# A change to a kernel

A Trainium2 kernel in raw Bass. Each change is traced through the code before it is run; then its result is given, and at the end why.

## The inputs

From the reference program:

~~~python
kernel_name = 'mk_xattn_ffn_d1_seqx_r4_91c804'
~~~

The reference program's inputs, by name, type and shape:

~~~text
x: float32 [4, 1024, 256]
ctx_1024: float32 [4, 77, 256]
mask_SxS2_ik0: int32 [1024, 77]
L0_xattn_Wq: float32 [256, 256]
L0_xattn_bq: float32 [256]
L0_xattn_Wk: float32 [256, 256]
L0_xattn_bk: float32 [256]
L0_xattn_Wv: float32 [256, 256]
L0_xattn_bv: float32 [256]
L0_xattn_Wo: float32 [256, 256]
L0_xattn_bo: float32 [256]
L0_ffn_gate_weight: float32 [32, 256]
L0_ffn_e_score_correction_bias: float32 [32]
L0_ffn_experts_gate_up: float32 [32, 256, 256]
L0_ffn_experts_down: float32 [32, 256, 128]
L0_ffn_shared_gate_w: float32 [256, 256]
L0_ffn_shared_up_w: float32 [256, 256]
L0_ffn_shared_down_w: float32 [256, 256]
~~~

## The kernel

This version passes the check below. Parts that the changes do not touch are left out, as marked.

~~~python
import concourse.bass as bass
from concourse import mybir
from contextlib import ExitStack
import itertools
import numpy as np
B, S, D = 4, 1024, 256
C, H, DH = 77, 16, 16
E, I, TOPK = 32, 128, 6
NG, GS, TOPG = 8, 4, 4
SI = 256
P = 128
KT = D // P
NT = B * S // P
SB = S // P
ROUTE_SCALE = 2.5
EPS = 1e-5
HC = H * C
NCH = -(-HC // P)
PV = DH + 1
HCOLS = 4 * C
MASKED = -float(2 ** 60)
REGION = B * S + P
SHARE = B * S // P
TAKEN, FIRST_TAKEN = -3.0e38, 3.0e38
ROWS = P + E * REGION
NTB = -(-((B * S * TOPK + E * (P - 1)) // P) // 16) * 16
RX = 12
# ... lines 28 to 40 stand in the diff
    return min(P * c // C, H - 3)
CONST = {}
def _const_layout():
    at = 0
    for name, n in (("ident", P), ("submask", 2), ("vmask", NCH * 3), ("half_neg", E), ("ones", P),
                    ("iota", E), ("regcol", 2), ("third", 3), ("tri", P), ("rep", HCOLS),
                    ("shares", E), ("step", 2 * NT + 2)):
        CONST[name] = (at, at + n)
        at += n
    return at
NCONST = _const_layout()
NFIRST = CONST["iota"][0]
def constants():
    c = np.zeros((P, NCONST + NTB), np.float32)
# ... lines 55 to 68 left out
    c[:, NCONST:] = np.arange(NTB)[None] + 1
# ... lines 70 to 72 left out
    put("ones", 1.0)
    put("rep", p == np.arange(HCOLS)[None] % C)
    put("shares", np.where(p < (REGION - P * SHARE) // SHARE, 2 * SHARE, SHARE) * np.arange(E)[None]
        + np.where(p < P // (2 * SHARE), 2 * SHARE, 0))
# ... lines 77 to 82 left out
def build(nc, x, mask, wq, wk, wv, wo, bqk, bvo, ctx_t, gate_w, gate_b, egu, edn, sgu, sdn, const_in, ids_in, out):
    fp32, bf16, i32, u32 = mybir.dt.float32, mybir.dt.bfloat16, mybir.dt.int32, mybir.dt.uint32
    ALU, ACT, AX = mybir.AluOpType, mybir.ActivationFunctionType, mybir.AxisListType
    rows = nc.dram_tensor("rows", (ROWS, D), fp32, kind="Internal").ap()
    yrows = nc.dram_tensor("yrows", (NTB * P, D), fp32, kind="Internal").ap()
    tabd = nc.dram_tensor("tabd", (5, E, NT), fp32, kind="Internal").ap()
    with ExitStack() as ctx:
        def sb(name, shape, dt=fp32):
            return ctx.enter_context(nc.sbuf_tensor(name, shape, dt))
        S_ = {}
        def sem(name):
            S_[name] = ctx.enter_context(nc.semaphore(name))
            return S_[name]
# ... lines 96 to 112 left out
        work = sb("work", [P, WORK])
# ... lines 114 to 124 left out
        gtop = sb("gtop", [P, 8])
        gleft = sb("gleft", [P, NG + 8 - TOPG])
        masked = sb("masked", [P, E + 8 - TOPK])
        etop = sb("etop", [P, 8])
        eleft = sb("eleft", [P, E + 8 - TOPK])
        sel = sb("sel", [P, NT, E], bf16)
        selcum = sb("selcum", [P, E], bf16)
        wsel = sb("wsel", [P, NT, E])
        wnorm = sb("wnorm", [P, 3, NT])
        place = sb("place", [P, E, NT])
        stepb = sb("stepb", [P, 2 * NT + 2], bf16)
        regionb = sb("regionb", [P, E], bf16)
# ... lines 137 to 143 stand in the diff
            v = base[:, at:at + n]
            names = "abcd"[:len(shape) - 1]
            if len(shape) > 2:
                v = v.rearrange("p (%s) -> p %s" % (" ".join(names), " ".join(names)),
                                **{k: d for k, d in zip(names[1:], shape[2:])})
            return v, at + n
        wk_sb, at = carve(wdn, 0, [P, KT, D])
        wv_sb, at = carve(wdn, at, [P, KT, D])
        ctxT, at = carve(wdn, at, [P, KT, B * C])
        vrows, at = carve(wdn, at, [P, B, D])
        bv_row, at = carve(wdn, at, [P, D])
        gb_row, at = carve(wdn, at, [P, E])
        bo_f, at = carve(wdn, at, [P, D])
        bo_r, at = carve(wdn, at, [P, D])
        bo_s, at = carve(wdn, at, [P, D])
        assert at <= E * D
        maskw = wgu[:, 0:S].bitcast(i32)
        bo_p = wgu[:, S:S + 3 * P]
        x1w = wdn[:, (E - NX) * D:]
        at = 0
        for shape in ([P, 2, D],) * 6 + ([P, 2, NCH * P], [P, NCH, P], [P, 4, D], [P, KT, D], [P, KT, D], [P, KT, E],
                      [P, 2, B, 2 * C], [P, B, NCH, 3, PV], [P, S // 2], [P, HCOLS // 2]):
            v_, at = carve(work, at, shape)
# ... lines 167 to 169 left out
        jrow = spare1.rearrange("p a d -> p (a d)")[:, 0:NTB]
        hold = spare1.rearrange("p a d -> p (a d)")[:, NTB:2 * D]
# ... lines 172 to 185 left out
        xe, at = carve(work, 0, [P, RX, D])
        xeT, at = carve(work, at, [P, 2, 2 * D])
        act, at = carve(work, at, [P, 2, 2 * I])
        hid, at = carve(work, at, [P, 2, 2 * I])
        eqk, at = carve(work, at, [P, TOPK, E])
        wst0, at = carve(work, at, [P, 2, 2 * KT * I])
        slotw, at = carve(work, at, [P, 2, 8])
        outb, at = carve(work, at, [P, 3, D])
        wst1a, at = carve(work, at, [P, 2 * KT * I])
        spare = work[:, at:at + 304]
        assert at <= 12 * 256 + 2 * NCH * P + NCH * P + 4 * D
        yg, yg_end = carve(work, 12 * 256 + 3 * NCH * P + 4 * D, [P, RG, D])
        bcA = yg[:, 0:4, :].rearrange("p a (e t) -> p (a e) t", t=NT)
        bcB = yg[:, 4:8, :].rearrange("p a (e t) -> p (a e) t", t=NT)
        ye, at = carve(work, yg_end, [P, YP, 2 * D])
        wst1b, at = carve(work, at, [P, 2 * KT * I])
        assert at <= WORK
        wst = [[wst0[:, 0, :], wst0[:, 1, :]], [wst1a, wst1b]]
        oh, at = carve(work, 12 * 256, [P, E * NT // P, NTB])
        begun, at = carve(work, at, [P, NT + 1])
        begun_i, at = carve(work, at, [P, NT + 1])
        fresh, at = carve(work, at, [P, NT])
        tab, at = carve(work, at, [P, 6 * NT])
        moved, at = carve(work, at, [P, 2 * NT + 2])
        slot, at = carve(work, at, [P, 2 * NT])
        odd, at = carve(work, at, [P, NT])
        odd_i, at = carve(work, at, [P, NT])
# ... lines 213 to 219 stand in the diff
        sc_ps = ctx.enter_context(nc.psum_tensor("sc_ps", [P, 4, 512], fp32))
        xT_ps = bank[1][:, 0:D].rearrange("p (k n) -> p k n", k=KT)
        q_ps = bank[1][:, 0:D]
        pT_ps = [bank[3], bank[2], bank[0]]
        pv_ps = bank[3][:, 0:H * PV]
        oT_ps = bank[0][:, 0:D]
        y_ps = bank[0][:, 0:D]
        x2T_ps = bank[2][:, 0:D].rearrange("p (k n) -> p k n", k=KT)
        lg_ps = bank[2][:, 0:E]
        rk_ps = bank[1][:, 0:E]
        gate_ps = sc_ps[:, 0, 0:SI]
        up_ps = sc_ps[:, 0, SI:2 * SI]
        dn_ps = sc_ps[:, 1, 0:D]
# ... lines 233 to 238 stand in the diff
        for name in ("ld_const ld_k ld_v ld_q ld_o ld_egu ld_edn ld_mask k_ps kbd_ready v_ps vrows vchunk_ps vbd_ready "
                     "top_ends bo_parts mask_ready repb_ready pad_ready probs_zero wg_free stats1_ready "
                     "gap mean1_ready norm1_ready tmp_ready var1_ready rstd1_ready "
                     "xn xT_ps xnT q_ps qT scores score_max0 score_max1 score_sub0 score_sub probs pT_ps0 pT_ps1 pT_ps2 pT0 pT1 pT2 pv o_rcp o "
                     "oT_ps oT y_ps x1 stats2 mv2 var2 rstd2 xn2 x2T_ps xn2T logits gate_exp "
                     "gate_add score sfc group expert sel rank place dest selcum "
                     "cum_ps fresh pos_ps sch tab tab_st tab_ld bc_ld named sch_ps table yaddr dest2 "
                     "ld_s up_ps th hidt dn_ps sbase ldn base wnorm "
                     "xeT_ps xeT gu_ps act hid laid0 laid1 ye_ps ye slotw part").split():
            sem(name)
# ... lines 249 to 254 stand in the diff
        out_sts = [sem(f"out_st{i}") for i in range(3)]
        def need(eng, name, t, per=1):
            eng.wait_ge(S_[name], (t + 1) * per)
        def freed(eng, name, t, ring, per=1):
            if isinstance(t, int) and t < ring:
                return
            eng.wait_ge(S_[name], (t - (ring - 1)) * per)
        def stored(eng, m, s):
            if s:
                eng.wait_ge(scat[m], s * 16 * TOPK)
        def read_out(eng, name, t, ahead):
            n = t + ahead + 1
            if not isinstance(n, int):
                eng.wait_ge(S_[name], n)
            elif n > 0:
                eng.wait_ge(S_[name], min(n, NT))
        def const(name):
            lo, hi = CONST[name]
            return cst[:, lo:hi]
# ... lines 274 to 280 left out
                step(tile)
        def at_tile(tile, lag, stage):
            got = tile(lag)
            if got is not None:
                stage(*got)
        def over_pairs(step):
            for n in range(-1, NPR + 2):
                def tile(lag, n=n):
                    i = n - lag
                    return (i, i % UB, i // UB) if 0 <= i < NPR else None
                step(tile, n)
        def load_table(engine, row, j, n, top):
            _, got = nc.values_load_multi_w_load_instructions(
# ... lines 294 to 299 stand in the diff
        def _(sp):
            for k in range(KT):
                sp.dma_start(ctxT[:, k, :].rearrange("p (b c) -> p b c", b=B),
                             ctx_t[:, k * P:(k + 1) * P, :].rearrange("b p c -> p b c")).then_inc(S_["ld_k"], 16)
            sp.dma_start(cst[:, 0:NFIRST], const_in[:, 0:NFIRST]).then_inc(S_["ld_const"], 16)
            for s in range(SB):
                sp.dma_start(store[:, s * B * D:(s + 1) * B * D].rearrange("p (b d) -> p b d", b=B),
                             x[:, s * P:(s + 1) * P, :].rearrange("b p d -> p b d")).then_inc(ld_x[s], 16)
                if s == 0:
                    sp.dma_start(cst[:, NFIRST:NCONST], const_in[:, NFIRST:NCONST]).then_inc(S_["ld_mask"], 16)
                    sp.dma_start(maskw[0:C, :], mask).then_inc(S_["ld_mask"], 16)
            sp.dma_start(jrow, const_in[:, NCONST:NCONST + NTB]).then_inc(S_["ld_s"], 16)
            need(sp, "pad_ready", 0)
            sp.dma_start(wsgu[:, :, :], sgu.rearrange("(k p) n -> p k n", p=P)).then_inc(S_["ld_s"], 16)
            sp.dma_start(wsdn[:, :, :], sdn.rearrange("(k p) n -> p k n", p=P)).then_inc(S_["ld_s"], 16)
            def ld_down(e0):
                sp.dma_start(wdn[:, e0 * D:(e0 + 4) * D].rearrange("p (e n) -> p e n", e=4),
                             edn[e0:e0 + 4].rearrange("e p n -> p e n")).then_inc(S_["ld_edn"], 16)
            def ld_experts(t, m, s):
                need(sp, "x1", t)
                if t == 0:
                    need(sp, "wg_free", 0)
                if t < E // 2:
                    e0 = 2 * t
                    sp.dma_start(wgu[:, e0 * 512:(e0 + 2) * 512].rearrange("p (e k n) -> p e k n", e=2, k=KT),
                                 egu[e0:e0 + 2].rearrange("e (k p) n -> p e k n", p=P)).then_inc(S_["ld_egu"], 16)
                elif t == E // 2 + (E - NX) // 4:
                    need(sp, "sbase", TS - 1)
                    ld_down(E - B)
                elif t < E // 2 + (E - NX) // 4:
                    if t == E // 2:
                        sp.wait_ge(S_["kbd_ready"], 2)
                        need(sp, "vbd_ready", 0, B + NCH)
                        sp.wait_ge(S_["bo_parts"], 9)
                    ld_down(4 * t - 2 * E)
            ahead = rows[0:E * REGION, :].rearrange("(e r) d -> r e d", r=REGION)
            def st_pads(t, m, s):
                if t >= NT - E // 4:
# ... lines 338 to 346 stand in the diff
                ld_down(E - NX + 4 * i)
            ld_behind(0)
            need(sp, "tab", 0)
            sp.dma_start(tabd.rearrange("q e t -> e q t"),
                         tab[0:E, NT:6 * NT].rearrange("e (q t) -> e q t", q=5)).then_inc(S_["tab_st"], 16)
            need(sp, "tab_st", 0, 16)
            sp.dma_start(pc[:, :, :], tabd[0:2].rearrange("q e t -> q (e t)").rearrange("q (p c) -> p q c", p=P)
                         ).then_inc(S_["tab_ld"], 16)
            for i in range(1, (NPL - 4) // 2):
# ... lines 356 to 361 stand in the diff
            starts = {}
            def ld_tile(j):
                if j % UB == 0:
                    for i, r in enumerate(load_table(mybir.EngineType.SP, 2, j, UB, ROWS - P)):
                        starts[j + i] = r
                if j >= RX:
                    need(sp, "xeT_ps", (j - RX) // 2)
                sp.dma_start(xe[:, j % RX, :], rows[bass.ds(starts.pop(j), P), :]).then_inc(ld_xe[j % RX], 16)
            def st_rows(i):
                need(sp, "ye", i)
                if i >= YP:
                    sp.wait_ge(y_st[i % YP], 16 * (i // YP))
                sp.dma_start(yrows[2 * i * P:2 * (i + 1) * P, :].rearrange("(p w) d -> p (w d)", w=2),
                             ye[:, i % YP, :]).then_inc(y_st[i % YP], 16)
            def st_out(t):
                need(sp, "part", t, TOPK)
                b, s = t % B, t // B
                sp.dma_start(out[b, s * P:(s + 1) * P, :], outb[:, t % 3, :]).then_inc(out_sts[t % 3], 16)
            def ld_bc(q, to):
                sp.dma_start(to.rearrange("p e t -> p (e t)"), tabd[q:q + 1].rearrange("q e t -> q (e t)").broadcast_to([P, E * NT])
# ... lines 382 to 387 left out
            need(sp, "base", NPL - 1)
            ld_bc(2, bcA)
            ld_bc(4, bcB)
            for n in range(OUT0 + NT * TOPK // 2):
                if n == 3:
                    need(sp, "yaddr", 1)
                    ld_bc(3, bcB)
                if n < NPR:
                    st_rows(n)
                    for j in (2 * n + RX, 2 * n + RX + 1):
                        if j < NTB:
# ... lines 399 to 402 left out
            for i in range(3):
                sp.wait_ge(out_sts[i], 16 * len(range(i, NT, 3)))
        @block.gpsimd
        def _(pool):
            pool.memset(padrow[:, :], 0.0).then_inc(S_["pad_ready"], 1)
# ... lines 408 to 412 left out
            def inverse_part(i):
                mine = slice(PARTS[i], PARTS[i + 1])
                need(pool, "var1_ready", i)
                pool.tensor_tensor(rstd1[:, mine], tmp1[:, 0, mine], const("half_neg")[:, 0:PARTS[i + 1] - PARTS[i]],
# ... lines 417 to 439 left out
            def inverse_std(t0, t1):
                def stage(t, m, s):
                    if not t0 <= t < t1:
                        return
                    need(pool, "var2", t)
                    freed(pool, "xn2", t, 2)
                    pool.tensor_tensor(rstd2[:, m % 2:m % 2 + 1], var2[:, m % 2:m % 2 + 1], const("half_neg")[:, 0:1],
                                       ALU.pow).then_inc(S_["rstd2"], 1)
                return stage
            def step(tile):
                at_tile(tile, 3, scatter(0))
                at_tile(tile, 0, inverse_std(NT - 2, NT))
                at_tile(tile, 3, scatter(1))
# ... lines 453 to 469 stand in the diff
                        gap(spare)
                    pool.indirect_dma_start(yg[:, g % RG, :], None, yrows[0:2 * n * P, :],
# ... lines 472 to 477 stand in the diff
        def _(a):
            a.dma_start(wk_sb[:, :, :], wk.rearrange("(k p) n -> p k n", p=P)).then_inc(S_["ld_k"], 16)
            a.dma_start(bias_qk[:, :], bqk).then_inc(S_["ld_k"], 16)
            a.dma_start(wv_sb[:, :, :], wv.rearrange("(k p) n -> p k n", p=P)).then_inc(S_["ld_v"], 16)
            a.dma_start(bv_row[0:1, :], bvo[0:1, :]).then_inc(S_["ld_v"], 16)
            a.dma_start(wq_sb[:, :, :], wq.rearrange("(k p) n -> p k n", p=P)).then_inc(S_["ld_q"], 16)
            for i in range(3):
                a.dma_start(bo_f[i:i + 1, :], bvo[1:2, :]).then_inc(S_["ld_o"], 16)
            for dst, src in ((wo_sb, wo), (wg_sb, gate_w)):
                a.dma_start(dst[:, :, :], src.rearrange("(k p) n -> p k n", p=P)).then_inc(S_["ld_o"], 16)
            a.dma_start(gbias[:, :], gate_b.rearrange("(a n) -> a n", a=1).broadcast_to([P, E])).then_inc(S_["ld_o"], 16)
            def ev_v(pair):
                def stage(t, m, s):
                    if t == 0:
                        need(a, "v_ps", 2 * pair + 1)
                        a.activation(vrows[0:C, 2 * pair:2 * pair + 2, :].rearrange("p b d -> p (b d)"),
                                     bank[2 + pair][0:C, :], ACT.Copy).then_inc(S_["vrows"], 1)
# ... lines 495 to 512 left out
            def exps(t, m, s):
                need(a, "score_sub", t)
                a.activation(probs[:, m % 2, 0:HC], probs[:, m % 2, 0:HC], ACT.Exp,
                             scale=float(DH) ** -0.5).then_inc(S_["probs"], 1)
# ... lines 517 to 525 left out
                need(a, "oT_ps", t)
                freed(a, "y_ps", t, 2)
                a.activation(oT[:, m % 2, :], oT_ps, ACT.Copy).then_inc(S_["oT"], 1)
            def ev_x2T(t, m, s):
                need(a, "x2T_ps", t)
                a.activation(store[:, t * D:(t + 1) * D].rearrange("p (k n) -> p k n", k=KT), x2T_ps,
                             ACT.Copy).then_inc(S_["xn2T"], 1)
            def half_tanh(t, m, s):
                need(a, "up_ps", t)
                a.activation(store[:, t * D:(t + 1) * D], gate_ps, ACT.Tanh, scale=0.5).then_inc(S_["th"], 1)
            def gate_exp(t, m, s):
                need(a, "logits", t)
                freed(a, "gate_add", t, 2)
# ... lines 539 to 548 stand in the diff
                at_tile(tile, -1, ev_xT)
                at_tile(tile, -1, ev_v(0))
                at_tile(tile, -1, ev_v(1))
                at_tile(tile, 2, ev_oT)
                at_tile(tile, 1, ev_pT(0))
            over_tiles(step)
            for one in scat:
                a.wait_ge(one, 16 * TOPK * NT // 4)
            a.wait_ge(S_["ld_egu"], 16 * (E // 2))
            a.wait_ge(S_["table"], 2)
            def ev_xeT(i, m, q):
                need(a, "xeT_ps", i)
# ... lines 561 to 568 left out
            def lay_weights(i, m, q):
                if m == 0:
                    for w, e in enumerate(load_table(mybir.EngineType.Activation, 0, 2 * i, 2 * UB, E - 1)):
# ... lines 572 to 577 left out
            def ev_ye(i, m, q):
# ... lines 579 to 581 left out
                if i >= YP:
                    a.wait_ge(y_st[i % YP], 16 * (i // YP))
                a.activation(ye[:, i % YP, :], ps8[6 + m % 2], ACT.Copy).then_inc(S_["ye"], 1)
# ... lines 585 to 591 left out
        def _(pe):
            mm = nc.tensor.matmul
            ident = const("ident")
            pe.wait_ge(S_["ld_k"], 64)
            for h in range(2):
                for k in range(KT):
                    last = mm(ps8[4 + h][:, 0:B * C], wk_sb[:, k, h * P:(h + 1) * P], ctxT[:, k, :],
                              start=k == 0, stop=k == KT - 1)
            last.then_inc(S_["k_ps"], 1)
            ones_row = const("ones")[0:1, :]
            pe.wait_ge(S_["ld_const"], 16)
            def v_row(b):
                to = bank[2 + b // 2][0:C, b % 2 * D:(b % 2 + 1) * D]
                for k in range(KT):
                    mm(to, ctxT[:, k, b * C:(b + 1) * C], wv_sb[:, k, :], start=k == 0, stop=False)
                mm(to, ones_row[:, 0:C], bv_row[0:1, :], start=False, stop=True).then_inc(S_["v_ps"], 1)
# ... lines 608 to 613 left out
            def v_chunks(c0, c1):
                def stage(t, m, s):
# ... lines 616 to 619 left out
                    for c in range(c0, c1):
# ... lines 621 to 623 left out
                        mm(vchunk[c].rearrange("p (b n) -> p b n", b=B), const("rep")[0:C, off:off + P],
# ... lines 625 to 636 left out
            def q_proj(t, m, s):
# ... lines 638 to 641 left out
                for h in range(2):
                    for k in range(KT):
                        last = mm(q_ps[:, h * P:(h + 1) * P], wq_sb[:, k, h * P:(h + 1) * P],
                                  xnT[:, m % 2, k * P:(k + 1) * P], start=k == 0, stop=k == KT - 1)
                last.then_inc(S_["q_ps"], 1)
            def qk(t, m, s):
# ... lines 648 to 657 left out
                for r in range(4):
                    mm(sc_ps[:, r, 0:HCOLS], maskb[:, bass.ds(s * P, P)], repb[:, :], start=True, stop=False,
                       skip_group_check=True)
                for h in range(2):
                    for r in range(4):
                        last = mm(sc_ps[:, r, h * 2 * C:(h + 1) * 2 * C],
# ... lines 664 to 687 left out
            def pv(f):
                def stage(t, m, s):
# ... lines 690 to 692 left out
                    for c in range(4 * f, min(4 * f + 4, NCH)):
                        n0 = chunk_head(c) * PV
                        last = mm(pv_ps[:, n0:n0 + 3 * PV], pT[:, c, :], vbd[:, m, c, :, :].rearrange("p a b -> p (a b)"),
# ... lines 696 to 706 left out
            def o_proj(t, m, s):
# ... lines 708 to 712 left out
                for k in range(KT):
                    mm(y_ps, oT[:, m % 2, k * P:(k + 1) * P], wo_sb[:, k, :], start=k == 0, stop=False)
                mm(y_ps, onesb[0:3, :], bo3[:, :], start=False, stop=True).then_inc(S_["y_ps"], 1)
# ... lines 716 to 723 left out
            def gate(t, m, s):
                need(pe, "xn2T", t)
                read_out(pe, "xn2T", t, 0)
                for k in range(KT):
                    last = mm(lg_ps, store[:, t * D + k * P:t * D + (k + 1) * P], wg_sb[:, k, :], start=k == 0,
                              stop=k == KT - 1)
                last.then_inc(S_["logits"], 1)
            def rank(t, m, s):
# ... lines 732 to 736 left out
                mm(rk_ps, trib[:, :], sel[:, t, :], start=True, stop=False)
                mm(rk_ps, onesb[:, :], regionb[:, :], start=False, stop=False)
                mm(rk_ps, onesb[:, :], selcum[:, :], start=False, stop=True).then_inc(S_["rank"], 1)
            def up(t, m, s):
# ... lines 741 to 745 left out
                for g in range(2):
                    for h in range(2):
                        for k in range(KT):
                            last = mm((gate_ps, up_ps)[g][:, h * P:(h + 1) * P],
# ... lines 750 to 752 left out
            def dn(t, m, s):
# ... lines 754 to 757 left out
                for k in range(KT):
                    last = mm(dn_ps, store[:, t * D + k * P:t * D + (k + 1) * P], wsdn[:, k, :], start=k == 0,
                              stop=k == KT - 1)
                last.then_inc(S_["dn_ps"], 1)
            def late_down(p):
# ... lines 763 to 768 left out
                for t in (t0, t0 + 1):
                    for k in range(KT):
                        last = mm(late_ps(p)[:, (t - t0) * D:(t - t0 + 1) * D],
# ... lines 772 to 780 left out
            def count_chosen(t0, t1):
                for t in range(t0, t1):
                    last = mm(cum_ps, sel[:, t, :], stepb[:, NT - t:2 * NT + 1 - t], start=t == 0, stop=t == NT - 1)
# ... lines 784 to 805 left out
                at_tile(tile, 4, late_downs)
                at_tile(tile, 2, o_proj)
                at_tile(tile, 3, tr_x2)
                at_tile(tile, 0, v_chunks(6, NCH))
                at_tile(tile, 4, up)
                at_tile(tile, 5, dn)
                at_tile(tile, 4, count_early)
                at_tile(tile, 1, pv(0))
                at_tile(tile, 1, pv(1))
                at_tile(tile, 1, pv(2))
                at_tile(tile, 4, rank)
                at_tile(tile, 0, late_first)
                at_tile(tile, 0, later_tr_p)
# ... lines 819 to 824 stand in the diff
            def lay_table():
                for c in range(E * NT // P):
                    need(pe, "named", c)
                    last = mm(sch_ps, const("ones")[:, 0:1], oh[:, c, :], start=c == 0, stop=c == E * NT // P - 1)
                last.then_inc(S_["sch_ps"], 1)
            count_chosen(NT - 2, NT)
            late_down(4)
            number_blocks()
            for p in range(5, NPL):
                if p == NPL - 3:
                    lay_table()
                late_down(p)
            pe.wait_ge(S_["table"], 2)
# ... lines 838 to 847 left out
            def gate_up(i, m, q):
                if m == 0:
                    for w, e in enumerate(load_table(mybir.EngineType.PE, 0, 2 * i, 2 * UB, E - 1)):
# ... lines 851 to 853 left out
                for w in range(2):
                    need(pe, f"laid{w}", i)
                    for g in range(2):
                        for k in range(KT):
                            last = mm(ps8[2 + m % 2][:, (2 * w + g) * P:(2 * w + g + 1) * P],
# ... lines 859 to 861 left out
            def down(i, m, q):
# ... lines 863 to 866 left out
                for w in range(2):
                    e = expert.pop(2 * i + w)
                    last = mm(ps8[6 + m % 2][:, w * D:(w + 1) * D], hid[:, m % 2, w * P:(w + 1) * P],
# ... lines 870 to 877 left out
        def _(v):
            tt, ts, red = v.tensor_tensor, v.tensor_scalar, v.tensor_reduce
# ... lines 880 to 888 left out
            def x_variance(half):
                h = slice(PARTS[half], PARTS[half + 1])
                need(v, "stats1_ready", half)
                tt(mean1[:, h], me[:, h], mo[:, h], ALU.add).then_inc(S_["mean1_ready"], 1)
                tt(tmp1[:, 0, h], me[:, h], mo[:, h], ALU.subtract).then_inc(S_["tmp_ready"], 1)
                tt(tmp1[:, 1, h], ve[:, h], vo[:, h], ALU.add).then_inc(S_["tmp_ready"], 1)
                v.wait_ge(S_["tmp_ready"], 4 * half + 2)
                tt(tmp1[:, 0, h], tmp1[:, 0, h], tmp1[:, 0, h], ALU.mult).then_inc(S_["tmp_ready"], 1)
                ts(tmp1[:, 1, h], tmp1[:, 1, h], 1.0 / D, EPS, ALU.mult, ALU.add).then_inc(S_["tmp_ready"], 1)
                v.wait_ge(S_["mean1_ready"], 2 * half + 1)
                ts(mean1[:, h], mean1[:, h], 0.5, None, ALU.mult).then_inc(S_["mean1_ready"], 1)
                v.wait_ge(S_["tmp_ready"], 4 * half + 4)
                v.scalar_tensor_tensor(tmp1[:, 0, h], tmp1[:, 0, h], 0.25, tmp1[:, 1, h], ALU.mult,
                                       ALU.add).then_inc(S_["var1_ready"], 1)
# ... lines 903 to 909 left out
            vm = const("vmask").rearrange("p (c j) -> p c j", c=NCH)
# ... lines 911 to 914 left out
            third = const("third")
            steps = (lambda: v.tensor_copy(hi, f),
# ... lines 917 to 920 left out
                     lambda: ts(acc3, hi, third[0:3, 0:1], None, ALU.mult),
                     lambda: v.scalar_tensor_tensor(acc3, mid, third[0:3, 1:2], acc3, ALU.mult, ALU.add),
                     lambda: v.scalar_tensor_tensor(acc3, lo, third[0:3, 2:3], acc3, ALU.mult, ALU.add),
# ... lines 924 to 928 left out
            for h in range(2):
                for sub in range(2):
                    last = ts(kbd[:, h, :, sub * C:(sub + 1) * C],
                              ps8[4 + h][:, 0:B * C].rearrange("p (b c) -> p b c", b=B),
                              bias_qk[:, 2 + h:3 + h], const("submask")[:, sub:sub + 1], ALU.add, ALU.mult)
# ... lines 934 to 936 left out
            v.tensor_copy(repb[:, :], const("rep")[0:C, :]).then_inc(S_["repb_ready"], 1)
            v.tensor_copy(trib[:, :], const("tri")).then_inc(S_["repb_ready"], 1)
            v.tensor_copy(onesb[:, :], const("ones")).then_inc(S_["repb_ready"], 1)
            v.tensor_copy(regionb[:, :], const("shares")).then_inc(S_["repb_ready"], 1)
            v.tensor_copy(stepb[:, :], const("step")).then_inc(S_["repb_ready"], 1)
            ts(maskb[:, :], maskw[0:C, :], 0.0, MASKED, ALU.is_equal, ALU.mult).then_inc(S_["mask_ready"], 1)
# ... lines 943 to 945 left out
            def late_values(t, m, s):
                if t:
                    return
                for c in range(NCH):
                    if c % 2 == 0:
                        need(v, "vchunk_ps", c + 1)
                    tt(vbd[:, :, c, :, 0:DH], vchunk[c].rearrange("p (b j d) -> p b j d", b=B, j=3),
                       vm[:, c, :].unsqueeze(1).unsqueeze(3).broadcast_to([P, B, 3, DH]), ALU.mult).then_inc(S_["vbd_ready"], 1)
                x_shift(1)
            def late_bias(t, m, s):
# ... lines 956 to 959 left out
                for i, one in enumerate(steps):
                    one().then_inc(S_["bo_parts"], 1)
# ... lines 962 to 984 left out
            def shift(half):
                def stage(t, m, s):
# ... lines 987 to 989 left out
                    last = tt(probs[:, m % 2, 0:HC].rearrange("p (r h c) -> p r h c", r=4, h=4)[:, 2 * half:2 * half + 2],
                              four(half), mx4[:, 2 * half:2 * half + 2, :].unsqueeze(3).broadcast_to([P, 2, 4, C]),
# ... lines 992 to 998 left out
            def normalise(t, m, s):
                need(v, "o_rcp", t)
                freed(v, "oT_ps", t, 2)
                tt(o[:, m % 2, :].rearrange("p (h n) -> p h n", h=H), pvv[:, :, 0:DH],
                   rsum[:, :].unsqueeze(2).broadcast_to([P, H, DH]), ALU.mult).then_inc(S_["o"], 1)
            def residual(t, m, s):
# ... lines 1005 to 1007 left out
                tt(x1_at(t), y_ps, store[:, bass.ds(t * D, D)], ALU.add).then_inc(S_["x1"], 1)
# ... lines 1009 to 1014 left out
            def x1_var_eps(t, m, s):
                need(v, "mv2", t)
                freed(v, "rstd2", t, 2)
                ts(var2[:, m % 2:m % 2 + 1], mv2[:, m % 2, 1:2], EPS, None, ALU.add).then_inc(S_["var2"], 1)
            def norm2(t, m, s):
                need(v, "rstd2", t)
                stored(v, m, s)
                ts(rowb[:, m, 0:D], x1_at(t), mv2[:, m % 2, 0:1], rstd2[:, m % 2:m % 2 + 1],
                   ALU.subtract, ALU.mult).then_inc(S_["xn2"], 1)
            iota = const("iota")
            def gate_add(t, m, s):
                need(v, "gate_exp", t)
                ts(gsum[:, :], gexp[:, m % 2, :], 1.0, None, ALU.add).then_inc(S_["gate_add"], 1)
# ... lines 1028 to 1030 left out
            def corrected(t, m, s):
                need(v, "score", t)
                tt(sfc[:, :], score[:, m % 2, :], gbias[:, :], ALU.add).then_inc(S_["sfc"], 1)
# ... lines 1034 to 1042 left out
            def mask_groups(t, m, s):
                v.wait_ge(S_["group"], 3 * t + 3)
                v.scalar_tensor_tensor(masked[:, 0:E].rearrange("p (g n) -> p g n", g=NG),
                                       gleft[:, 0:NG].unsqueeze(2).broadcast_to([P, NG, GS]), TAKEN,
# ... lines 1047 to 1054 left out
            def expert_select(t, m, s):
                v.wait_ge(S_["expert"], 3 * t + 3)
                ts(sel[:, t, :], eleft[:, 0:E], TAKEN, None, ALU.is_equal).then_inc(S_["sel"], 1)
# ... lines 1058 to 1060 left out
            def gated(i):
                def stage(t, m, s):
                    mine = store[:, t * D:(t + 1) * D]
                    if i == 0:
                        need(v, "th", t)
                        v.scalar_tensor_tensor(mine, mine, 1.0, gate_ps, ALU.add, ALU.mult).then_inc(S_["hidt"], 1)
# ... lines 1067 to 1070 left out
            def add_shared(t, m, s):
                if t < TS:
                    need(v, "dn_ps", t)
                    tt(store[:, t * D:(t + 1) * D], dn_ps, x1_at(t), ALU.add).then_inc(S_["sbase"], 1)
# ... lines 1075 to 1077 left out
            def count_on(t, m, s):
                need(v, "rank", t)
                tt(selcum[:, :], selcum[:, :], sel[:, t, :], ALU.add).then_inc(S_["selcum"], 1)
# ... lines 1081 to 1083 left out
            def late_base(p):
# ... lines 1085 to 1087 left out
                tt(store[:, t * D:(t + 2) * D].rearrange("p (b d) -> p b d", b=2),
                   late_ps(p).rearrange("p (b d) -> p b d", b=2), x1, ALU.add).then_inc(S_["base"], 1)
# ... lines 1090 to 1126 left out
            v.memset(slot[0:E, 0:NT], 0.0).then_inc(S_["sch"], 1)
            v.memset(run[0:E, :, 0:NT], 0.0).then_inc(S_["sch"], 1)
            pos1, row, code, a_old, a_new = (tab[0:E, (1 + i) * NT:(2 + i) * NT] for i in range(5))
            back, lack, differ = moved[0:E, 0:NT + 1], moved[0:E, NT + 1:NT + 2], moved[0:E, NT + 2:2 * NT + 2]
            total = begun[0:E, NT:NT + 1]
            odd_int = odd_i[0:E, :].bitcast(i32)
            begun_int = begun_i[0:E, :].bitcast(i32)
            def begin_blocks():
                need(v, "cum_ps", 0)
                ts(begun_int, cum_ps, float(P - 1), None, ALU.add).then_inc(S_["sch"], 1)
                v.wait_ge(S_["sch"], 3)
                ts(begun_int, begun_int, 7, None, ALU.logical_shift_right).then_inc(S_["sch"], 1)
                v.wait_ge(S_["sch"], 4)
                v.tensor_copy(begun[0:E, :], begun_int).then_inc(S_["sch"], 1)
                v.wait_ge(S_["sch"], 5)
                v.scalar_tensor_tensor(lack, total, float(P), cum_ps[:, NT:NT + 1], ALU.mult,
                                       ALU.subtract).then_inc(S_["sch"], 1)
                tt(fresh[0:E, :], begun[0:E, 1:NT + 1], begun[0:E, 0:NT], ALU.subtract).then_inc(S_["fresh"], 1)
                ts(thr[0:E, :], begun[0:E, 0:NT], float(2 * P), const("regcol")[0:E, 0:1], ALU.mult,
                   ALU.add).then_inc(S_["sch"], 1)
                ts(code, begun[0:E, 0:NT], float(P * E), const("regcol")[0:E, 1:2], ALU.mult,
                   ALU.add).then_inc(S_["sch"], 1)
                v.wait_ge(S_["sch"], 8)
                ts(back, begun[0:E, :], total, lack, ALU.is_equal, ALU.mult).then_inc(S_["sch"], 1)
                v.wait_ge(S_["sch"], 9)
                v.scalar_tensor_tensor(row, back[:, 1:NT + 1], -float(E), code, ALU.mult, ALU.add).then_inc(S_["sch"], 1)
                v.scalar_tensor_tensor(thr[0:E, :], back[:, 0:NT], -2.0, thr[0:E, :], ALU.mult, ALU.add).then_inc(S_["sch"], 1)
                v.scalar_tensor_tensor(differ, back[:, 1:NT + 1], -float(P), back[:, 0:NT], ALU.add,
                                       ALU.subtract).then_inc(S_["sch"], 1)
            def follow_blocks():
                need(v, "pos_ps", 0)
                v.scalar_tensor_tensor(pos1, pos_ps, 1.0, fresh[0:E, :], ALU.add, ALU.mult).then_inc(S_["sch"], 1)
                v.wait_ge(S_["sch"], 13)
                ts(odd_int, pos1, 0.0, None, ALU.add).then_inc(S_["sch"], 1)
                v.wait_ge(S_["sch"], 14)
                ts(odd_int, odd_int, 1, None, ALU.bitwise_and).then_inc(S_["sch"], 1)
                v.wait_ge(S_["sch"], 15)
                v.tensor_copy(odd[0:E, :], odd_int).then_inc(S_["sch"], 1)
                v.wait_ge(S_["sch"], 16)
                v.scalar_tensor_tensor(slot[0:E, NT:2 * NT], odd[0:E, :], (P - 1) / P, pos1, ALU.mult,
                                       ALU.add).then_inc(S_["sch"], 1)
                v.wait_ge(S_["sch"], 17)
                v.scalar_tensor_tensor(differ, differ, 2 / P, slot[0:E, NT:2 * NT], ALU.mult, ALU.add).then_inc(S_["sch"], 1)
                before = slot[0:E, :]
                for i in range(5):
                    v.wait_ge(S_["sch"], i + 18)
                    after = run[0:E, i % 2, :]
                    tt(after[:, NT:2 * NT], before[:, NT:2 * NT], before[:, NT - 2 ** i:2 * NT - 2 ** i],
                       ALU.max).then_inc(S_["sch"], 1)
                    before = after
                last = before[:, NT - 1:2 * NT - 1]
                v.wait_ge(S_["sch"], 23)
                v.scalar_tensor_tensor(a_old, last, float(P), thr[0:E, :], ALU.mult, ALU.subtract).then_inc(S_["sch"], 1)
                tt(apart[0:E, :], differ, last, ALU.subtract).then_inc(S_["sch"], 1)
                v.wait_ge(S_["sch"], 25)
                ts(a_new, apart[0:E, :], float(P), None, ALU.mult).then_inc(S_["tab"], 1)
            def name_blocks():
                need(v, "tab_ld", 0, 16)
                v.wait_ge(S_["ld_s"], 48)
                for c in range(E * NT // P):
                    ts(oh[:, c, :], jrow, pc[:, 0, c:c + 1], pc[:, 1, c:c + 1], ALU.is_equal,
                       ALU.mult).then_inc(S_["named"], 1)
            def read_table():
                need(v, "sch_ps", 0)
                ts(codes[:, 0:NTB], sch_ps, float(E - 1), None, ALU.add).then_inc(S_["sch"], 1)
# ... lines 1192 to 1197 stand in the diff
                    v.scalar_tensor_tensor(bcA, place[:, :, :], float(E), bcA, ALU.mult, ALU.is_ge).then_inc(S_["yaddr"], 1)
                    return
                need(v, "yaddr", i - 1)
                if i == 1:
                    tt(bcA, bcA, bcB, ALU.mult).then_inc(S_["yaddr"], 1)
                if i == 2:
                    v.wait_ge(S_["bc_ld"], 48)
                    tt(bcA, bcA, bcB, ALU.add).then_inc(S_["yaddr"], 1)
                if i == 3:
                    v.scalar_tensor_tensor(bcA, place[:, :, :], 2.0, bcA, ALU.mult, ALU.add).then_inc(S_["yaddr"], 1)
                if i == 4:
                    v.scalar_tensor_tensor(place[:, :, :], place[:, :, :], 0.0, bcA, ALU.is_gt,
                                           ALU.mult).then_inc(S_["yaddr"], 1)
            def address_slots(t0, t1):
                if t0 == 0:
                    need(v, "yaddr", 0, 5)
                    for one in scat:
                        v.wait_ge(one, 16 * TOPK * NT // 4)
                for t in range(t0, t1):
                    v.max(dest[:, t, :], place[:, :, t]).then_inc(S_["dest2"], 1)
            begin_blocks()
            late_base(3)
            follow_blocks()
            for p in range(4, NPL - 4):
                late_base(p)
            red(wnorm[:, 0, :], wsel[:, :, :], AX.X, ALU.add).then_inc(S_["wnorm"], 1)
            v.wait_ge(S_["wnorm"], 1)
            ts(wnorm[:, 1, :], wnorm[:, 0, :], 1e-20, None, ALU.add).then_inc(S_["wnorm"], 1)
            v.wait_ge(S_["wnorm"], 2)
            v.reciprocal(wnorm[:, 2, :], wnorm[:, 1, :]).then_inc(S_["wnorm"], 1)
            v.wait_ge(S_["wnorm"], 3)
            ts(wnorm[:, 0, :], wnorm[:, 2, :], ROUTE_SCALE, None, ALU.mult).then_inc(S_["wnorm"], 1)
            v.wait_ge(S_["wnorm"], 4)
# ... lines 1231 to 1239 stand in the diff
                freed(v, "ye_ps", i, 2)
                tt(hid[:, m % 2, :].rearrange("p (w n) -> p w n", w=2), act[:, m % 2, :].rearrange("p (w n) -> p w n", w=2),
                   ps8[2 + m % 2].rearrange("p (w n) -> p w n", w=2)[:, :, I:2 * I], ALU.mult).then_inc(S_["hid"], 1)
            def slot_weights(t):
                freed(v, "slotw", t, 1, 3)
                tt(eqk[:, :, :], place[:, :, t].unsqueeze(1).broadcast_to([P, TOPK, E]),
                   dest[:, t, 0:TOPK].unsqueeze(2).broadcast_to([P, TOPK, E]), ALU.is_equal).then_inc(S_["slotw"], 1)
                v.wait_ge(S_["slotw"], 3 * t + 1)
                v.scalar_tensor_tensor(eqk[:, :, :], eqk[:, :, :], wnorm[:, 0, t:t + 1],
                                       wsel[:, t, :].unsqueeze(1).broadcast_to([P, TOPK, E]), ALU.mult,
                                       ALU.mult).then_inc(S_["slotw"], 1)
                v.wait_ge(S_["slotw"], 3 * t + 2)
                if t >= 2:
                    need(v, "part", t - 2, TOPK)
                red(slotw[:, t % 2, 0:TOPK], eqk[:, :, :], AX.X, ALU.add).then_inc(S_["slotw"], 1)
            def add_rows(t, k):
# ... lines 1256 to 1264 left out
                v.scalar_tensor_tensor(outb[:, t % 3, :], yg[:, g % RG, :], slotw[:, t % 2, k:k + 1], so_far, ALU.mult,
                                       ALU.add).then_inc(S_["part"], 1)
            def combine(n):
                for g in (2 * (n - ADD0), 2 * (n - ADD0) + 1):
# ... lines 1269 to 1274 left out
            def lay_weights(i, m, q):
                if m == 0:
                    for w, e in enumerate(load_table(mybir.EngineType.DVE, 0, 2 * i, 2 * UB, E - 1)):
# ... lines 1278 to 1280 left out
                v.tensor_copy(wst[0][m % 2], wgu[:, bass.ds(named.pop(2 * i) * 512, 512)]).then_inc(S_["laid0"], 1)
# ... lines 1282 to 1295 left out
            for n in range(NPR + 2, ADD0 + NT * TOPK // 2):
                combine(n)
def kernel(x, ctx_1024, mask_SxS2_ik0, L0_xattn_Wq, L0_xattn_bq, L0_xattn_Wk, L0_xattn_bk, L0_xattn_Wv, L0_xattn_bv,
# ... lines 1299 to 1306 left out
    const, ids = constants()
    arrays = {
# ... lines 1309 to 1316 left out
        "sdn": np.asarray(L0_ffn_shared_down_w).T, "const": const, "ids": ids,
# ... lines 1318 to 1324 left out
~~~

## The check

Each version is built for the chip and then run in the instruction-level simulator with its race detector on. The run must end, and the outputs must be finite and agree with the reference within bounds. A version can fail by a data race, a semaphore race, a deadlock, NaN or inf, wrong values, a read of memory that it has not written, or a refusal by the build. The simulator fills memory that was never written with NaN and refuses most reads of bytes that still belong to an earlier tile.

## Change 1, to the kernel above

~~~diff
--- before.py
+++ after.py
@@ -28,13 +28,14 @@
 YP = 4
 PARTS = (0, 4, 16, NT)
 RG = 10
-ADD0 = 24
+ADD0 = 21
 OUT0 = ADD0 + 3
 NPR = NTB // 2
 UA, UB = 4, 8
 WORK = 13056
 TS = 8
 NPL = (NT - TS) // 2
+FILL0, FILL = 32, 8
 CLEARS = TOPK * NT - (NT - 4)
 NX = NT - TS
 def chunk_head(c):
@@ -137,7 +138,7 @@
         dest = sb("dest", [P, NT, 8], u32)
         padrow = sb("padrow", [P, D])
         pc = sb("pc", [P, 2, E * NT // P])
-        table = sb("table", [1, 4 * P], i32)
+        table = sb("table", [1, 4 * P + YP * NT], i32)
         att = []
         def carve(base, at, shape):
             n = int(np.prod(shape[1:]))
@@ -213,7 +214,7 @@
         run, at = carve(work, at, [P, 2, 2 * NT])
         apart, at = carve(work, at, [P, NT])
         thr, at = carve(work, at, [P, NT])
-        codes, at = carve(work, at, [P, 2 * P])
+        codes, at = carve(work, at, [P, 2 * P + YP * NT])
         codes = codes[0:1, :].bitcast(i32)
         assert at <= 12 * 256 + 3 * NCH * P
         bank = [ctx.enter_context(nc.psum_tensor(f"bank{i}", [P, 512], fp32)) for i in range(4, 8)]
@@ -233,6 +234,7 @@
         cum_ps = bank[3][0:E, 0:NT + 1]
         pos_ps = bank[3][0:E, 64:64 + NT]
         sch_ps = bank[3][0:1, P:P + NTB]
+        begun_ps = bank[3][0:1, P + NTB:P + NTB + NT]
         VB = (4, 6, 7, 4, 6)
         ps8 = [sc_ps[:, i, :] for i in range(4)] + [b[:, :] for b in bank]
         vchunk = [ps8[VB[c // 2]][:, (c % 2) * B * 3 * DH:(c % 2 + 1) * B * 3 * DH] for c in range(NCH)]
@@ -249,6 +251,7 @@
         ld_x = [sem(f"ld_x{i}") for i in range(SB)]
         scat = [sem(f"scat{i}") for i in range(4)]
         pads_st = sem("pads_st")
+        fill_st = sem("fill_st")
         ld_xe = [sem(f"ld_xe{i}") for i in range(RX)]
         y_st = [sem(f"y_st{i}") for i in range(YP)]
         ld_y = [sem(f"ld_y{i}") for i in range(RG)]
@@ -294,6 +297,11 @@
                 table[0:1, row * P + j:row * P + j + n], engines=(engine,), min_val=0, max_val=top,
                 skip_runtime_bounds_check_because="the table's entries are clipped to this range where it is made")
             return got
+        def load_known(t, n):
+            at = 4 * P + t * YP
+            _, got = nc.values_load_multi_w_load_instructions(
+                table[0:1, at:at + n * YP], engines=(mybir.EngineType.Pool,), min_val=16, max_val=16 * NPR // YP)
+            return [got[i * YP:(i + 1) * YP] for i in range(n)]
         def stored_before(t):
             return min(NPR, -(-(((t + 1) * P * TOPK + E * (P - 1)) // P) // 2))
         @block.sync
@@ -338,9 +346,15 @@
                     e0 = 4 * (t - NT + E // 4)
                     sp.dma_start(ahead[0:P, e0:e0 + 4, :],
                                  padrow[:, :].unsqueeze(1).broadcast_to([P, 4, D])).then_inc(pads_st, 16)
+            def st_zeros(t, m, s):
+                b0 = FILL0 + FILL * (t - 4)
+                if FILL0 <= b0 < NTB:
+                    sp.dma_start(yrows[b0 * P:(b0 + FILL) * P, :].rearrange("(p j) d -> p j d", p=P),
+                                 padrow[:, :].unsqueeze(1).broadcast_to([P, FILL, D])).then_inc(fill_st, 16)
             def step(tile):
                 at_tile(tile, 0, ld_experts)
                 at_tile(tile, 0, st_pads)
+                at_tile(tile, 0, st_zeros)
             over_tiles(step)
             def ld_behind(i):
                 need(sp, "base", 2 * i + 1)
@@ -356,6 +370,7 @@
                 ld_behind(i)
             sp.wait_ge(S_["table"], 2)
             sp.wait_ge(pads_st, 16 * E // 4)
+            sp.wait_ge(fill_st, 16 * ((NTB - FILL0) // FILL))
             for one in scat:
                 sp.wait_ge(one, 16 * TOPK * NT // 4)
             sp.wait_ge(S_["gap"], CLEARS)
@@ -453,17 +468,16 @@
                 at_tile(tile, 0, inverse_std(0, NT - 2))
                 at_tile(tile, 0, late_inverse)
             over_tiles(step)
+            known = []
             def gather(t):
                 n = stored_before(t)
+                if t % 4 == 0:
+                    known.extend(load_known(t, 4))
                 need(pool, "dest2", t)
+                for one, stored_by in zip(y_st, known[t]):
+                    pool.wait_ge(one, stored_by)
                 for k in range(TOPK):
                     g = t * TOPK + k
-                    if g == 0:
-                        for i in range(n - YP, n):
-                            pool.wait_ge(y_st[i % YP], 16 * (i // YP + 1))
-                    elif k % 2 == 0 and n - 1 + k // 2 < NPR:
-                        i = n - 1 + k // 2
-                        pool.wait_ge(y_st[i % YP], 16 * (i // YP + 1))
                     if g >= RG:
                         need(pool, "part", g - RG)
                     if t < NT - 1:
@@ -472,6 +486,7 @@
                                             bass.IndirectOffsetOnAxis(ap=dest[:, t, k:k + 1], axis=0)
                                             ).then_inc(ld_y[g % RG], 16)
             need(pool, "base", NPL - 1)
+            pool.wait_ge(S_["table"], 3)
             for t in range(NT):
                 gather(t)
         @block.scalar
@@ -539,10 +554,10 @@
                 a.activation(gexp[:, m % 2, :], lg_ps, ACT.Exp, scale=-1.0).then_inc(S_["gate_exp"], 1)
             def step(tile):
                 at_tile(tile, 2, ev_pT(1))
-                at_tile(tile, 5, half_tanh)
                 at_tile(tile, 1, exps)
                 at_tile(tile, 0, ev_q)
                 at_tile(tile, 4, ev_x2T)
+                at_tile(tile, 5, half_tanh)
                 at_tile(tile, -1, norm1)
                 at_tile(tile, 1, ev_pT(2))
                 at_tile(tile, 4, gate_exp)
@@ -819,6 +834,7 @@
             over_tiles(step)
             def number_blocks():
                 need(pe, "fresh", 0)
+                mm(begun_ps, const("ones")[0:E, 0:1], begun[0:E, 1:NT + 1], start=True, stop=True)
                 mm(pos_ps, const("tri")[0:E, 0:E], fresh[0:E, :], start=True, stop=False)
                 mm(pos_ps, const("ones")[0:E, 0:E], begun[0:E, 0:NT], start=False,
                    stop=True).then_inc(S_["pos_ps"], 1)
@@ -1192,6 +1208,14 @@
                 v.wait_ge(S_["sch"], 26)
                 ts(table[:, 0:NTB], codes[:, 0:NTB], E - 1, None, ALU.bitwise_and).then_inc(S_["table"], 1)
                 ts(table[:, 2 * P:2 * P + NTB], codes[:, 0:NTB], 5, None, ALU.logical_shift_right).then_inc(S_["table"], 1)
+            def count_stored():
+                by_tile = codes[:, 2 * P:2 * P + YP * NT].rearrange("p (t r) -> p t r", r=YP)
+                for r in range(YP):
+                    ts(by_tile[:, :, r], begun_ps, float(2 * YP - 1), float(2 * YP - 1 - 2 * r), ALU.max,
+                       ALU.add).then_inc(S_["sch"], 1)
+                v.wait_ge(S_["sch"], 26 + YP)
+                ts(table[:, 4 * P:4 * P + YP * NT], codes[:, 2 * P:2 * P + YP * NT], 3, 4, ALU.logical_shift_right,
+                   ALU.logical_shift_left).then_inc(S_["table"], 1)
             def address_rows(i):
                 if i == 0:
                     v.wait_ge(S_["bc_ld"], 32)
@@ -1231,9 +1255,10 @@
             name_blocks()
             late_base(NPL - 4)
             read_table()
+            count_stored()
             for p in range(NPL - 3, NPL):
                 late_base(p)
-            v.wait_ge(S_["table"], 2)
+            v.wait_ge(S_["table"], 3)
             v.wait_ge(S_["ld_egu"], 16 * (E // 2))
             def hidden(i, m, q):
                 need(v, "act", i)
~~~

### Trace

1. Hunks in order.
- Constants: `ADD0` 24→21, so `OUT0` 27→24; new `FILL0, FILL = 32, 8`.
- `table` grows from 512 to 512+128 words; `codes` from 256 to 384 words.
- `begun_ps`: partition 0 of `bank[3]`, columns 352:384.
- New semaphore `fill_st`; new `load_known` on Pool.
- SP: `st_zeros` writes `yrows`; a new wait on `fill_st`.
- Pool: static waits on `y_st` become register waits, plus `wait_ge(S_["table"], 3)`.
- ACT: `half_tanh` moves behind `exps`, `ev_q` and `ev_x2T`.
- PE: one more matmul in `number_blocks`.
- DVE: `count_stored`, and a wait for `table` 3.

2. Constants. (24576+4064)//128 = 223, rounded up to 16s gives NTB = 224, so NPR = 112. NT = 32, NPL = 12, NCH = 10.

3. Zero fill. `b0 = FILL0 + FILL * (t - 4)`: t=0..3 gives 0..24, refused by `FILL0 <= b0`. t=4 gives 32, t=15 gives 120, t=27 gives 216, t=28 gives 224, refused. That is 24 DMAs, and `16 * ((NTB - FILL0) // FILL)` = 384 = 24·16. The source `padrow` is zeroed before `need(sp, "pad_ready", 0)` on the same queue. Can a late zero overwrite a stored row? SP waits for the full 384 before any `st_rows`. The full count means every byte landed, as the Trainium skill's DMA page states. Closed.

4. Space. `codes`: oh ends at 3072+1792=4864, then 4897, 4930, 4962, tab 5154, moved 5220, slot 5284, odd 5348, run 5476, apart 5508, thr 5540, codes 5924. The limit is 6912. The new words 5796:5924 overlay pT (5632:6912), which the old codes already entered, and later wst0 (5312:6336). Both halves of wst0 are `wst[0]`, filled by DVE itself after its `wait_ge(S_["table"], 3)`. ACT's wst1a starts at 7120. Closed. `table` grows by 512 bytes.

5. `begun_ps`. The matmul takes `const("ones")[0:E, 0:1]` and `begun[0:E, 1:NT+1]`, both fp32 on partitions 0:32, giving 1×32. `begun` is complete because `need(pe, "fresh", 0)` follows DVE's wait for `sch` 5. Does start=True harm a neighbour? `cum_ps` is a finished group, and the PSUM page says only bits are cleared, not data. `pos_ps` opens its own group afterwards and `sch_ps` later again; neither names columns 352:384. The data therefore survives.

6. Could PE write bank 3 while DVE reads `begun_ps`? PE passes `table` 2 before `count_stored` is done. The printed expert user of bank 3 is `down` through `ps8[6 + m % 2]`; it multiplies `hid`, which DVE makes only after waiting for `table` 3. The lines defining `late_ps` are left out, so whether any `late_down(5..11)` uses bank 3 cannot be read. What is printed shows PE issuing `late_down(4)` between the closing of `cum_ps` and DVE's reading of it, and `late_down(9)` just after `lay_table`, so bank 3 would be an awkward choice there. No clash is found.

7. `count_stored` arithmetic. Pairs needed are ceil(b/2); ring r holds floor((b+7-2r)/8) of them. The code forms max(b,7)+7-2r, shifts right 3 and left 4: 16 times that count. b=32: 39, 37, 35, 33 → 4 each → 64. b=37: 44, 42, 40, 38 → 5, 5, 5, 4 → 19 pairs, right. b=224: 231→28→448 = `16 * NPR // YP`. Least value: 7+1=8→16 = `min_val`. The float values are small integers written to an i32 view; both shifts are bit operations on i32. `sch` was 26 after `read_table`; four increments give 30 = 26+YP. `table` becomes 3. Closed.

8. Is the count of begun blocks the right bound? `pos_ps` numbers a new block by blocks begun earlier plus fresh ones of lower experts. A tile's tokens use the old or the tile's fresh block of an expert, so block numbers stay below the sum of `begun[:, t+1]`. The column `begun[0:E, 1:NT+1]` is exactly that. Correct.

9. Pool loads. `load_known(0,4)` reads table[512:528], t=28 reads 624:640, the end of the tensor. `pool.wait_ge(S_["table"], 3)` precedes. Each load yields 16 registers, the number that PE's `load_table(..., 2 * UB, ...)` takes. `known` is never popped: 128 handles in all, 16 in use at a time. Whether handles held in a list stay allocated is builder behaviour, not decided by the printed lines.

10. Register waits on `y_st`. `st_rows(i)` waits for `16 * (i // YP)` before reissuing on its ring, so one store per semaphore is in flight and a multiple of 16 names a unique completed store. No semaphore race.

11. The source is `yrows[0:2 * n * P, :]` with static n: 19 for t=0, 22 for t=1. With b=32, only 16 pairs are awaited, so pairs 16..18 may be in flight inside that view. Rows actually indexed are below block 32 and stored. Blocks 32..37 are at least zeroed, ordered before any `y_st` on SP. Would the detector charge the whole view? In the base, pad writes go from SP into `rows` while Pool scatters into the same regions, with no printed wait between them, so whole-view charging of indirect transfers appears not to be used. The scatter's own lines are left out. This remains a possible race, not a certain one. If tile 0 left an expert unchosen, unfilled blocks below 32 could also be unstored, yet none is indexed; 768 choices over 32 experts average 24.

12. Deadlock through `ADD0`. DVE step n=21+3t begins tile t's additions. `gather(t)` needs at worst pairs to 18+3t. `over_pairs` ends at n=NPR+1, so a pair's last stage has lag at most 2: step 20+3t, before 21+3t. Last tile: pair 111, step 113 at the latest, additions from 114. SP's printed bound starts from OUT0=24, when `st_rows` through at least 23 are issued. The removed waits asked for pair n+1 at k=4, 20+3t, which the old 24 allowed for. `dest2` placement is left out.

13. `half_tanh` move. It waits for `up_ps`. In PE's step, `tr_x2` stands before `up`, so the input of `ev_x2T(n-4)` is issued before `up(n-5)`. The scores share bank `sc_ps[:, 0]` with `gate_ps`, so the softmax subtraction should be over before `up`. For `ev_q(n)`, q_proj's waits and DVE's stage order are left out; a cycle through bank 1's rank readout cannot be excluded, but no printed line makes one.

14. Weighing. Counts, sizes, PSUM columns and semaphores agree. The riskiest new access is the gather with dynamic waits; `for one, stored_by in zip(y_st, known[t])` covers every indexed row. Remaining doubts are, in order, whole-view race charging, an ACT cycle, and register supply. A pass is forecast.

Verdict before the run: it passes the check (chance of passing: 66 in 100).

### Result

The version passed the check. It also gave the right result on a Trainium2 chip.

## Why change 1 passed

A near version failed with a data race:

~~~text
RaceCondition: Single-core race (core 0)
WRITE(work) without proper synchronization with prior op READ(work) which is DVE instruction #1020, but this WRITE is only synchronized with DVE instructions through #1019.
Prior Instruction I-17633 : DVE TensorScalarPtr wait:S[sch]>=30 out=[dt.int32@table_set+512:[[640, 1], [1, 128]]] in=[dt.int32@work_set+5796:[[13056, 1], [1, 128]], 3, 4] op0=AluOpType.logical_shift_right reverse0=False op1=AluOpType.logical_shift_left reverse1=False apply_transpose=False is_tensor_scalar_addr=False is_scalar_tensor_tensor=False is_tensor_tensor_scan=False negate_second_output=False  update:S[table]++1
[cut]
~~~

From that version to this one (the hunks that bear on the fault; 5 others are left out):

~~~diff
--- before.py
+++ after.py
@@ -1248,8 +1256,8 @@
             late_base(NPL - 4)
             read_table()
+            count_stored()
             for p in range(NPL - 3, NPL):
                 late_base(p)
-            count_stored()
-            v.wait_ge(S_["table"], 2)
+            v.wait_ge(S_["table"], 3)
             v.wait_ge(S_["ld_egu"], 16 * (E // 2))
             def hidden(i, m, q):
~~~

The place most likely to break is the tail of `codes`, `work` words 5796:5924. It lies inside `wst0` (5312:6336), which DVE refills in the expert phase with `v.tensor_copy(wst[0][m % 2], ...)`. The last instruction of `count_stored` still reads that tail. Here it increments `table` to 3, and `v.wait_ge(S_["table"], 3)` holds DVE until the read has finished.

The near version ran `count_stored()` after the last `late_base` and then waited only for `table` 2, which `read_table` alone supplies. Its message names the shift pair reading `work_set+5796` (128 words) as DVE #1020, with a later write to `work` ordered only through #1019. The message cuts off the writer; it is likely that `tensor_copy`, whose first half 5312:5824 already overlaps.

The deciding rule follows from the message, given that writer: program order on DVE does not count as completion for the race detector, so a write over bytes that an earlier DVE instruction reads needs a wait that covers that read (here, on that instruction's own increment) or an explicit drain. The Trainium skill's Vector engine page measures the kindred read-after-write case.

The two versions also differ in five hunks that are not printed, so the moved call and the wait at 3 were not run as the only difference.

The trace in hindsight. The forecast was right. Step 4 decided it: it placed the new codes words over `wst0` and closed the overlap with DVE's own wait for `table` 3, the line the near version lacked, though step 14 called the gather riskier. 24 fills and 384, 5924 words, 16 to 448, 19+3t pairs and step 114 against pair 111 at step 113 at the latest all recount.

The result settles for the checker the doubts on whole-view charging (step 11), the ACT order (13) and the register handles (9); the chip run also gave the right result. Steps 6, 11, 12 and 13 rested partly on left-out lines. Step 11's inference about how the detector charges indirect transfers was a guess.

To carry over. When a scratch buffer that overlays later-phase storage gains a new last reader, raise the wait guarding the reuse to count that reader's own increment, even when reader and overwriter are both on the Vector engine.
